# A change to a kernel

A Trainium2 kernel in raw Bass. Each change is traced through the code before it is run; then its result is given, and at the end why.

## The inputs

From the reference program:

~~~python
kernel_name = 'mk_seq_preln_d1_jaxref_r8_d4a0fb'
~~~

The reference program's inputs, by name, type and shape:

~~~text
L0_attn_x: float32 [2, 1024, 128]
L0_attn_Wq: float32 [512, 128]
L0_attn_Wk: float32 [512, 128]
L0_attn_Wv: float32 [1024, 128]
L0_attn_Wg: float32 [1024, 128]
L0_attn_Wo: float32 [128, 1024]
L0_attn_gn_weight: float32 [1024]
L0_attn_gn_bias: float32 [1024]
L0_ffn_centroids: float32 [8, 128]
L0_ffn_ln_g: float32 [8, 128]
L0_ffn_ln_b: float32 [8, 128]
L0_ffn_W1: float32 [8, 128, 512]
L0_ffn_b1: float32 [8, 512]
L0_ffn_W2: float32 [8, 512, 128]
L0_ffn_b2: float32 [8, 128]
~~~

## The kernel

This version passes the check below. Parts that the changes do not touch are left out, as marked.

~~~python
from contextlib import ExitStack
import numpy as np
import concourse.bass as bass
from concourse import mybir
F32 = mybir.dt.float32
F32R = mybir.dt.float32r
I32 = mybir.dt.int32
U32 = mybir.dt.uint32
ALU = mybir.AluOpType
ACT = mybir.ActivationFunctionType
AX = mybir.AxisListType
ds = bass.ds
P = 128
B, T, HID = 2, 1024, 128
H, D, V = 8, 64, 128
NC = T // P
HP = H // 2
E, F = 8, 512
FC = F // P
EPS = 1e-5
# ... lines 21 to 28 stand in the diff
_at = 0
def _col(n):
    global _at
# ... lines 32 to 37 left out
C_KCOS = _col(NC * H * D // 2)
# ... lines 39 to 41 left out
C_SLOT = _col(SLOTS)
C_SLOT_ROW = _col(SLOTS)
C_FIRST = _col(E)
C_STEP = _col(E * NT)
C_TOK = _col(NT)
C_ONES = _col(P)
C_ALL = _at
# ... lines 49 to 75 left out
def preln_retention_moe_kernel(nc, x_in, wqkvg_in, wo_in, gn_in, cen_in, lng_in, lnb_in,
                               w1_in, b1_in, w2_in, b2_in, const_in, out):
    ctx = ExitStack()
    with ctx:
        def sb(name, shape, dt=F32):
            return ctx.enter_context(nc.sbuf_tensor(name, shape, dt))
        def sem(name):
            return ctx.enter_context(nc.semaphore(name))
        bucket = nc.dram_tensor("bucket", (ROWS, ROW), F32, kind="Internal").ap()
        cst = sb("cst", [P, C_ALL])
# ... lines 86 to 93 left out
        lng = sb("lng", [P, E])
        lnb = sb("lnb", [P, E])
        w1 = sb("w1", [P, E * F])
        w2 = sb("w2", [P, E, FC, HID])
        b2_rep = sb("b2_rep", [P, E * HID])
        b1 = sb("b1", [P, E * FC])
# ... lines 100 to 102 left out
        rot_q = sb("rot_q", [P, B, 512])
# ... lines 104 to 107 left out
        prob = sb("prob", [P, B, 2, 512])
        state = sb("state", [P, B, HP * V])
# ... lines 110 to 130 left out
        bankA, bankB, bankC, bankD = [ctx.enter_context(nc.psum_tensor(f"bank{c}", [P, 512], F32)) for c in "ABCD"]
        ring = [bankA, bankD, bankB, bankC]
        bankU = [[ctx.enter_context(nc.psum_tensor(f"bankU{b}{par}", [P, 512], F32)) for par in range(2)] for b in range(B)]
        route = sb("route", [P, 128])
        best, first = [route[:, 2 * k:2 * k + 2] for k in range(2)]
        eq, placed = [route[:, 16 + 16 * k:32 + 16 * k].rearrange("p (b e) -> p b e", b=B) for k in range(2)]
        home_row = route[:, 48:50]
        counts = sb("counts", [P, 2, B * E], F32R)
        chosen_r, before_r = counts[:, 0, :], counts[:, 1, :]
        chosen, before = [counts[:, k, :].bitcast(F32).rearrange("p (b e) -> p b e", b=B) for k in range(2)]
        tri_ones = sb("tri_ones", [P, 2, P], F32R)
        ntile, tile_end, zero8 = [route[0:1, 80 + 8 * k:88 + 8 * k] for k in range(3)]
# ... lines 143 to 153 stand in the diff
        resid = sgf[:, 1536:2048].rearrange("p (r n) -> p r n", r=RING)
        exT = sgf[:, 2048:2048 + 2 * P].rearrange("p (a t) -> p a t", a=2)
        hidT = sgf[:, 2560:3584].rearrange("p (a c t) -> p a c t", a=2, c=FC)
# ... lines 157 to 162 stand in the diff
        kcos_t = cst[:, C_KCOS].rearrange("p (n h d) -> p n h d", n=NC, h=H)
        ksin_t = cst[:, C_KSIN].rearrange("p (n m) -> p n m", n=NC)
        eps_t = cst[:, C_EPS].rearrange("p (n h) -> p n h", n=NC)
        mask_t = cst[:, C_MASK].unsqueeze(1).broadcast_to([P, HP, P])
        def rotated(n, i):
            if i % 2 == 0:
                return rot_q[:, i // 2, :]
            return rot_k[:, ds(n % 2, 1), i // 2, :].rearrange("p a m -> p (a m)")
        def rotated_at(odd, i):
            return rot_k[:, odd, i // 2, :] if i % 2 else rot_q[:, i // 2, :]
# ... lines 173 to 179 left out
        w1_in_sem = sem("w1_in_sem")
        w2_in_sem = sem("w2_in_sem")
        b_in = [sem("b1_in_sem"), sem("b2_in_sem")]
# ... lines 183 to 191 left out
        sc_mm, sc_done = sem("sc_mm"), sem("sc_done")
# ... lines 193 to 196 left out
        wo_mm, x2_done = sem("wo_mm"), sem("x2_done")
        z_var, z_rstd, z_nb, z2_done, rn_done, rs_done = (sem(n) for n in ("z_var", "z_rstd", "z_nb", "z2_done", "rn_done", "rs_done"))
        cen_mm, cen_done = sem("cen_mm"), sem("cen_done")
        x2T_mm, x2T_done, lg_mm, lg_done = sem("x2T_mm"), sem("x2T_done"), sem("lg_mm"), sem("lg_done")
        filled = sem("filled")
        fill_in = [sem(f"fill_in{n}") for n in range(NC)]
        pay_out = [sem(f"pay_out{b}") for b in range(B)]
        dve = sem("dve_chain")
        pool_init, pool_chain = sem("pool_init"), sem("pool_chain")
        chosen_done, rank_mm, rank_read, to_row_done, id_done = (
            sem(n) for n in ("chosen_done", "rank_mm", "rank_read", "to_row_done", "id_done"))
        plan_done = sem("plan_done")
        e_in = [sem(f"e_in{i}") for i in range(LOADS)]
        e_out = [sem(f"e_out{i}") for i in range(RING)]
        totals_mm = sem("totals_mm")
# ... lines 212 to 217 stand in the diff
            def load_experts():
                sp.dma_start(w1[:, :], w1_in).then_inc(w1_in_sem, 16)
                sp.dma_start(w2[:, :, :, :], w2_in).then_inc(w2_in_sem, 16)
                sp.dma_start(b1[:, :], b1_in).then_inc(b_in[0], 16)
                sp.dma_start(b2_rep[:, :], b2_in.partition_broadcast(P)).then_inc(b_in[1], 16)
            def load_keys_table(n0, n1, done):
                for cols in (C_KCOS, C_KSIN):
                    w = (cols.stop - cols.start) // NC
                    s = slice(cols.start + n0 * w, cols.start + n1 * w)
                    sp.dma_start(cst[:, s], const_in[:, s]).then_inc(done, 16)
            x_rows = x_in.rearrange("b (n p) d -> p b n d", p=P)
            sp.dma_start(x_all[:, :, 0, :], x_rows[:, :, 0, :]).then_inc(x_in_sem[0], 16)
            for i, s in enumerate(W_PARTS):
                sp.dma_start(w_raw[:, s], wqkvg_in[:, s]).then_inc(w_in[i], 16)
                if i == 0:
                    sp.dma_start(cst[:, C_ID], const_in[:, C_ID]).then_inc(id_in, 16)
                elif i == 1:
                    sp.dma_start(x_all[:, :, 1, :], x_rows[:, :, 1, :]).then_inc(x_in_sem[1], 16)
            sp.dma_start(cst[:, P:C_KCOS.start], const_in[:, P:C_KCOS.start]).then_inc(c_in[0], 16)
            load_keys_table(0, 1, c_in[0])
            for b in range(B):
                sp.dma_start(x_all[:, b, 2:NC, :], x_rows[:, b, 2:NC, :]).then_inc(x_in_sem[2], 16)
            sp.dma_start(cst[:, C_MASK.start:C_ALL], const_in[:, C_MASK.start:C_ALL]).then_inc(c_in[1], 16)
            sp.dma_start(gn[:, :, :], gn_in).then_inc(small_in, 16)
            sp.dma_start(cen[:, :], cen_in).then_inc(small_in, 16)
            sp.dma_start(lng[:, :], lng_in).then_inc(small_in, 16)
            sp.dma_start(lnb[:, :], lnb_in).then_inc(small_in, 16)
            sp.dma_start(wo[:, :, :], wo_in).then_inc(wo_in_sem, 16)
            load_keys_table(1, 2, k_in[0])
            load_keys_table(2, NC, k_in[1])
            sp.wait_ge(filled, 1)
            blocks = bucket[0:E * NTOK, :].rearrange("(e n p r) c -> p e n (r c)", e=E, n=NC, p=P)
            fill_row = fill[:, :].unsqueeze(1)
            for n in range(NC):
                if n == 2:
                    load_experts()
# ... lines 254 to 267 stand in the diff
            def link(ins):
                chain["n"] += 1
                ins.then_inc(pool_chain, 1)
                pool.wait_ge(pool_chain, chain["base"] + chain["n"])
# ... lines 272 to 275 left out
            last_row = pool.to_reg(ROWS - 1)
            last_token = pool.to_reg(NTOK - 1)
            def rstd(out_ap, in_ap):
                return pool.tensor_tensor(out_ap, in_ap, half_row[:, 0:in_ap.shape[1]], ALU.pow)
            def rstd_heads(n, b):
                pool.wait_ge(u_var, 2 * n + b + 1)
                link(rstd(rs_u[:, b, :], ve_u[:, b, :]))
                pool.tensor_tensor(nb_u[:, b, :], mean_u[:, b, :], rs_u[:, b, :], ALU.mult).then_inc(u_rstd, 1)
            def rotate(n, i):
                pool.wait_ge(rot_mul, 4 * n + i + 1)
                pool.tensor_tensor(rotated(n, i), rotated(n, i), rot_sin[:, i % 2, :], ALU.add).then_inc(rot_add, 1)
# ... lines 287 to 294 left out
            def rows_ready(n):
                pool.wait_ge(to_row_done, n + 1)
                pool.wait_ge(rn_done, n + 1)
                pool.wait_ge(rs_done, n + 1)
                pool.wait_ge(id_done, n + 1)
            def to_bucket():
                for b in range(B):
                    pool.indirect_dma_start(out=bucket, in_=rows[:, b, :], in_offset=None,
                                            out_offset=bass.IndirectOffsetOnAxis(ap=to_row[:, b:b + 1], axis=0),
                                            bounds_check=last_row, oob_is_err=False).then_inc(pay_out[b], 16)
# ... lines 305 to 312 left out
            def add_rows(n, stored):
# ... lines 314 to 318 left out
                pool.tensor_tensor(rows[:, :, 0:HID], x2[:, :, :], z2[:, :, :], ALU.add).then_inc(rs_done, 1)
            def step(n, prev2, prev):
# ... lines 321 to 325 left out
                if prev:
                    gate(n - 1, 2)
                    if prev2:
                        rows_ready(n - 2)
                    gate(n - 1, 3)
                if prev2:
                    to_bucket()
                rstd_heads(n, 0)
                rstd_heads(n, 1)
# ... lines 335 to 348 stand in the diff
                rows_ready(n - 1)
                to_bucket()
                rstd_tokens(n)
                add_rows(n, True)
                pool.wait_ge(fill_in[n], 32)
                rows_ready(n)
                to_bucket()
            def rstd_x(i, c):
                pool.wait_ge(x_var, i + 1)
                link(rstd(rs_x[:, c], ve_x[:, c]))
                pool.tensor_tensor(nb_x[:, c], mean_x[:, c], rs_x[:, c], ALU.mult).then_inc(x_nb, 1)
# ... lines 360 to 363 left out
            pool.tensor_tensor(w_lo[:, values], w_raw[:, values], w_hi[:, values].bitcast(F32), ALU.subtract).then_inc(v_lo_done, 1)
# ... lines 365 to 375 left out
                step(n, True, True)
                assert chain["n"] == links, chain["n"]
# ... lines 378 to 392 stand in the diff
                act.wait_ge(xT_mm, n)
                if isinstance(n, int) and n == 1:
                    act.wait_ge(x_nb, 2)
                for b in range(B):
                    a = act.activation(xn[:, b, :], x_all[:, b, ds(n, 1), :].rearrange("p a d -> p (a d)"), ACT.Identity,
                                       scale=rs_x[:, ds(n * B + b, 1)], bias=nb_x[:, ds(n * B + b, 1)])
                a.then_inc(xn_done, 1)
            def x_high(n):
                act.wait_ge(xT_mm, n + 1)
                act.activation(xT_hi[:, :, :].rearrange("p b t -> p (b t)"), bankU[0][1][:, 0:B * P], ACT.Copy).then_inc(xT_hi_done, 1)
            def normalise_heads(n, b, heads):
                act.wait_ge(u_rstd, 2 * n + b + 1)
                for h in heads:
                    a = act.activation(z[:, b, h * V:(h + 1) * V], bankU[b][h % 2][:, (h // 2) * V:(h // 2 + 1) * V], ACT.Identity,
                                       scale=rs_u[:, b, h:h + 1], bias=nb_u[:, b, h:h + 1])
# ... lines 408 to 415 left out
            def weigh_heads(n, j):
                act.wait_ge(zT_mm, 4 * n + 1 + j)
                for h in (2 * j, 2 * j + 1):
                    a = act.activation(yT[:, h, :], bankU[j // 2][j % 2][:, (h % 2) * 256:(h % 2) * 256 + 256], ACT.Identity,
                                       scale=gn[:, 0, h:h + 1], bias=gn[:, 1, h:h + 1])
# ... lines 421 to 434 left out
            def step(n, prev, next2):
# ... lines 436 to 445 left out
                if prev:
                    copy_x2(n - 1, bankU[0][0])
                normalise_heads(n, 1, range(HP, H)).then_inc(z_done, 1)
                if prev:
                    copy_v(n + 1, 2, v_high_done)
                    copy_v(n + 1, 3, v_high_done)
                    if next2:
                        x_high(n + 2)
# ... lines 454 to 471 stand in the diff
                act.wait_ge(w_in[i], 16)
                act.activation(w_hi[:, s], w_raw[:, s], ACT.Copy).then_inc(w_hi_done, 1)
                if i == 0:
                    x_high(0)
                elif i == 2:
# ... lines 477 to 488 left out
            with act.Fori(2, NC - 2) as n:
                step(n, True, True)
# ... lines 491 to 508 stand in the diff
                fetch_weights(k + 2)
        @block.tensor
        def _(pe):
# ... lines 512 to 515 left out
            def x_turn(n):
                pe.wait_ge(xn_done, n + 1)
                for b in range(B):
                    mm = pe.transpose(bankU[0][1][:, b * P:(b + 1) * P], xn[:, b, :], ident)
                mm.then_inc(xT_mm, 1)
# ... lines 521 to 555 left out
            def turn_z(n, logits_read, has_x):
# ... lines 557 to 559 left out
                for j in range(4):
                    if j == 0 and logits_read is not None:
                        pe.wait_ge(lg_done, logits_read)
                    if j == 1 and has_x:
                        pe.wait_ge(xT_lo_done, n + 3)
                    for h in (2 * j, 2 * j + 1):
                        for b in range(B):
                            c = (h % 2) * 256 + b * P
                            mm = pe.transpose(bankU[j // 2][j % 2][:, c:c + P], z[:, b, h * V:(h + 1) * V], ident)
                    mm.then_inc(zT_mm, 1)
            def turn_qk(n, odd):
                for i in range(4):
                    pe.wait_ge(rot_add, 4 * n + i + 1)
                    pe.wait_ge(v_low_done if i < 2 else v_high_done, 2 * n + i % 2 + 1)
# ... lines 574 to 582 stand in the diff
                pe.wait_ge(qkT_done[b], 2 * n + 2)
                for h in range(H):
# ... lines 585 to 587 left out
                    mm = pe.matmul(ring[2 * b + par][:, p * P:(p + 1) * P], k, q, start=True, stop=True)
                    if h >= H - 2:
                        mm.then_inc(sc_mm, 1)
            def project_out_pair(n, j):
                pe.wait_ge(y_dve, j + 1)
                for h in (2 * j, 2 * j + 1):
                    for b in range(B):
                        mm = pe.matmul([bankC, bankU[0][0]][b][:, 0:HID], yT[:, h, b * P:(b + 1) * P], wo[:, h, :],
                                       start=(h == 0), stop=(h == H - 1))
                return mm
            def project_out(n):
                pe.wait_ge(y_done, 4 * n + 4)
                for b in range(B):
                    for h in range(H):
                        mm = pe.matmul(bankA[:, b * HID:(b + 1) * HID], yT[:, h, b * P:(b + 1) * P], wo[:, h, :],
                                       start=(h == 0), stop=(h == H - 1))
                mm.then_inc(wo_mm, 1)
            def retain(n, b, prev):
                pe.wait_ge(sc_done, 4 * n + 2 * b + 2)
                if prev:
                    pe.wait_ge(za_done, 4 * n - 2 + 2 * b)
                    pe.wait_ge(st_done, 2 * n - 1 + b)
                if prev:
                    for p in range(HP):
                        for par in range(2):
                            hs = slice(par * D, (par + 1) * D)
                            pe.matmul(bankU[b][par][:, p * V:(p + 1) * V], qkT[hs, 2 * b, p * P:(p + 1) * P],
                                      state[hs, b, p * V:(p + 1) * V], start=p == 0, stop=False, skip_group_check=True)
                for p in range(HP):
                    for par in range(2):
                        h = 2 * p + par
                        mm = pe.matmul(bankU[b][par][:, p * V:(p + 1) * V], prob[:, b, par, p * P:(p + 1) * P],
                                       v_sb[:, b, h * V:(h + 1) * V], start=not prev, stop=True, skip_group_check=True)
                mm.then_inc(u_mm, 1)
# ... lines 622 to 638 left out
            def step(n, odd, prev2, prev, next2):
# ... lines 640 to 655 left out
                if prev:
                    pe.wait_ge(z_done, 2 * n + 1)
                    turn_x2(n - 1, bankU[0][0])
                project_v(n + 1, prev, True)
                if prev:
                    logits(n - 1, bankU[0][0])
                if next2:
                    pe.wait_ge(z_done, 2 * n + 1)
                    x_turn(n + 2)
                turn_qk(n + 1, 1 - odd)
# ... lines 666 to 700 stand in the diff
            pe.wait_ge(w_lo_done, 3)
            project_qk(0, sg_done, [1, 2, 3, 4])
# ... lines 703 to 709 left out
            pe.matmul(bankU[0][0][:, 256:256 + E], cst[:, C_ONES], cen[:, :], start=True, stop=True).then_inc(cen_mm, 1)
# ... lines 711 to 713 left out
            with pe.Fori(1, NC // 2 - 1) as m:
                for odd in range(2):
# ... lines 716 to 749 stand in the diff
                    mm = pe.matmul(bankU[1][k % 2][:, 0:HID], hidT[:, k % 2, c, :], w2_cur[:, k % RING, c * HID:(c + 1) * HID],
                                   start=(c == 0), stop=(c == FC - 1))
# ... lines 752 to 764 stand in the diff
            def link(ins):
                chain["n"] += 1
                ins.then_inc(dve, 1)
                eng.wait_ge(dve, chain["base"] + chain["n"])
            def merge_stats(st, mean, tmp):
                eng.tensor_tensor(tmp[0], st[:, :, 1], st[:, :, 4], ALU.subtract)
                eng.tensor_tensor(tmp[1], st[:, :, 2], st[:, :, 5], ALU.add)
                link(eng.tensor_tensor(tmp[2], st[:, :, 1], st[:, :, 4], ALU.add))
                eng.tensor_scalar(mean, tmp[2], -0.5, None, ALU.mult)
                link(eng.tensor_tensor(tmp[0], tmp[0], tmp[0], ALU.mult))
                link(eng.scalar_tensor_tensor(out=tmp[1], in0=tmp[0], scalar=P / 4.0, in1=tmp[1], op0=ALU.mult, op1=ALU.add))
            def x_low(n):
                eng.wait_ge(xT_hi_done, n + 1)
                eng.tensor_tensor(xT_lo[:, :, :].rearrange("p b t -> p (b t)"), bankU[0][1][:, 0:B * P],
                                  xT_hi[:, :, :].rearrange("p b t -> p (b t)").bitcast(F32), ALU.subtract).then_inc(xT_lo_done, 1)
# ... lines 780 to 807 left out
            def normalise_heads(n, b, heads):
                eng.wait_ge(u_rstd, 2 * n + b + 1)
                for h in heads:
                    ins = eng.tensor_scalar(z[:, b, h * V:(h + 1) * V], bankU[b][h % 2][:, (h // 2) * V:(h // 2 + 1) * V],
                                            rs_u[:, b, h:h + 1], nb_u[:, b, h:h + 1], ALU.mult, ALU.add)
                ins.then_inc(z_dve, 1)
            def state_add(n, b, has_prev):
                eng.wait_ge(st_mm, 2 * n + b + 1)
                bank = [bankB, bankC][b]
                if has_prev:
                    ins = eng.tensor_tensor(state[:, b, :], bank[:, :], state[:, b, :], ALU.add)
                else:
                    ins = eng.tensor_copy(state[:, b, :], bank[:, :])
                ins.then_inc(st_done, 1)
# ... lines 822 to 824 left out
            def copy_qk(n):
                for i in range(2):
                    eng.wait_ge(qkT_mm, 4 * n + i + 1)
# ... lines 828 to 840 stand in the diff
                with nc.allow_low_precision(reason="a sum of whole numbers below 2 ** 24, one of them not zero"):
                    eng.tensor_reduce(to_row[:, :], placed, AX.X, ALU.add).then_inc(to_row_done, 1)
            def choose(n):
                eng.wait_ge(lg_done, n + 1)
                link(eng.tensor_tensor(before_r[:, 0:E], before[:, 1, :], chosen[:, 1, :], ALU.add))
                link(eng.tensor_reduce(best, logit[:, :, :], AX.X, ALU.max))
                link(eng.tensor_tensor(eq, logit[:, :, :], per_token(best, E), ALU.is_ge))
                link(eng.tensor_tensor(eq, eq, cst[:, C_FIRST].unsqueeze(1).broadcast_to([P, B, E]), ALU.mult))
                link(eng.tensor_reduce(first, eq, AX.X, ALU.max))
                eng.tensor_scalar(home_row, first, -float(NTOK), float(E * NTOK), ALU.mult, ALU.add)
                link(eng.tensor_tensor(chosen_r.rearrange("p (b e) -> p b e", b=B), eq, per_token(first, E), ALU.is_equal))
                eng.tensor_tensor(before_r[:, E:2 * E], before[:, 0, :], chosen[:, 0, :], ALU.add).then_inc(chosen_done, 1)
                eng.wait_ge(chosen_done, n + 1)
            def mask_scores(n):
                for i in range(4):
                    eng.wait_ge(sc_mm, 4 * n + i + 1)
                    eng.tensor_tensor(prob[:, i // 2, i % 2, :].rearrange("p (h n) -> p h n", h=HP),
                                      ring[i][:, :].rearrange("p (h n) -> p h n", h=HP), mask_t, ALU.mult).then_inc(sc_done, 1)
            def token_stats(n):
                eng.wait_ge(x2_done, n + 1)
                for b in range(B):
                    ins = eng.bn_stats(st_z[:, b, :], x2[:, b, :])
# ... lines 863 to 890 left out
            def step(n, prev2, prev, next2):
# ... lines 892 to 914 left out
                    x_low(n + 2)
                if prev:
# ... lines 917 to 928 stand in the diff
                choose(n - 1)
                gate(n, 0)
                normalise_tokens(n - 1)
                gate(n, 1)
                place_tokens(n - 1, bankA, True)
# ... lines 934 to 942 left out
            def x_stats(i, n0, n1):
                eng.wait_ge(x_in_sem[i], [16, 16, 16 * B][i])
                for n in range(n0, n1):
                    for b in range(B):
                        ins = eng.bn_stats(st_x[:, n * B + b, :], x_all[:, b, n, :])
# ... lines 948 to 951 left out
            def normalise_first():
                eng.wait_ge(x_nb, 1)
                for b in range(B):
                    ins = eng.tensor_scalar(xn[:, b, :], x_all[:, b, 0, :], rs_x[:, b:b + 1], nb_x[:, b:b + 1], ALU.mult, ALU.add)
# ... lines 956 to 979 left out
            eng.scalar_tensor_tensor(out=centred[:, :], in0=bankU[0][0][:, 256:256 + E], scalar=-1.0 / HID, in1=cen[:, :],
                                     op0=ALU.mult, op1=ALU.add).then_inc(cen_done, 1)
# ... lines 982 to 987 left out
                step(n, True, True, True)
                assert chain["n"] == links, chain["n"]
# ... lines 990 to 1019 stand in the diff
                if k >= 2:
                    eng.wait_ge(y_mm, k - 1)
                eng.wait_ge(h_mm, k + 1)
# ... lines 1023 to 1031 stand in the diff
                eng.wait_ge(resid_done, k + 1)
                if k >= RING:
                    eng.wait_ge(e_out[k % RING], 16 * (k // RING))
                eng.tensor_tensor(eout[:, k % RING, :], bankU[1][k % 2][:, 0:HID], resid[:, k % RING, :], ALU.add).then_inc(eo_done, 1)
# ... lines 1036 to 1048 stand in the diff
    from concourse.bass_utils import run_bass_kernel_spmd
    def a(v):
        return np.asarray(v)
    c = np.ascontiguousarray
    ins = {
        "x": c(a(L0_attn_x)),
        "wqkvg": c(np.concatenate([a(w) for w in (L0_attn_Wg, L0_attn_Wq, L0_attn_Wk, L0_attn_Wv)], 0).T),
        "wo": c(a(L0_attn_Wo).reshape(HID, H, V).transpose(2, 1, 0)),
# ... lines 1057 to 1072 left out
~~~

## The check

Each version is built for the chip and then run in the instruction-level simulator with its race detector on. The run must end, and the outputs must be finite and agree with the reference within bounds. A version can fail by a data race, a semaphore race, a deadlock, NaN or inf, wrong values, a read of memory that it has not written, or a refusal by the build. The simulator fills memory that was never written with NaN and refuses most reads of bytes that still belong to an earlier tile.

## Change 1, to the kernel above

~~~diff
--- before.py
+++ after.py
@@ -21,8 +21,10 @@
 NTOK = B * T
 NT = NTOK // P
 SLOTS = NT + E - 1
+EARLY = NT - 2 * B - (E - 1)
+LATE = SLOTS - EARLY
 RING = 4
-LOADS = 8
+LOADS = 11
 ROW = 2 * HID + 8
 ROWS = E * NTOK + (SLOTS - NT) * P
 W_PARTS = (slice(0, 512), slice(512, 1024), slice(1024, 2048), slice(2048, 3072))
@@ -143,11 +145,15 @@
         to_row = sb("to_row", [P, B], U32)
         plan = rot_sin[0:1, :, :].rearrange("p a n -> p (a n)")
         over = plan[:, 0:E * NT].rearrange("p (e j) -> p e j", e=E)
-        below = plan[:, 128:128 + SLOTS * E].rearrange("p (k e) -> p k e", e=E)
-        below2 = plan[:, 320:320 + SLOTS * (E - 1)].rearrange("p (k e) -> p k e", e=E - 1)
-        passed, begun, ahead, home = [plan[:, 512 + 32 * k:512 + 32 * k + SLOTS] for k in range(4)]
+        below = plan[:, 128:128 + LATE * E].rearrange("p (k e) -> p k e", e=E)
+        below2 = plan[:, 320:320 + LATE * (E - 1)].rearrange("p (k e) -> p k e", e=E - 1)
+        passed, begun, ahead, home = [plan[:, 512 + 32 * k:512 + 32 * k + LATE] for k in range(4)]
         expert_i = sb("expert_i", [1, SLOTS], I32)
         row_i = sb("row_i", [1, SLOTS], I32)
+        early_end = route[0:1, 104:105 + E]
+        early_done = route[0:1, 114:114 + E]
+        left, step_back = [route[0:1, 52 + 8 * k:60 + 8 * k] for k in range(2)]
+        late_row = plan[:, 704:704 + LATE]
         sgf = sg[:, :, :, :].rearrange("p a h n -> p (a h n)")
         erow = w_raw[:, 0:LOADS * ROW].rearrange("p (r n) -> p r n", r=LOADS)
         eout = sgf[:, 1024:1536].rearrange("p (r n) -> p r n", r=RING)
@@ -157,6 +163,15 @@
         w1_cur = qkT[:, 0:2, :]
         w2_cur = v_sb[:, :, :].rearrange("p b (r n) -> p (b r) n", n=F)
         b1_cur = sb("b1_cur", [P, RING, FC])
+        early_w = cst[:, C_KCOS.start:C_KCOS.start + 2 * EARLY * F].rearrange("p (i a n) -> p i a n", i=2, a=EARLY)
+        early_b1 = sb("early_b1", [P, EARLY, FC])
+        early_xT = state[:, :, :].rearrange("p b n -> p (b n)")[:, 0:EARLY * P].rearrange("p (a t) -> p a t", a=EARLY)
+        early_resid = rot_q[:, :, :].rearrange("p b n -> p (b n)")[:, 0:EARLY * HID].rearrange("p (a d) -> p a d", a=EARLY)
+        prob_flat = prob[:, :, :, :].rearrange("p b r n -> p (b r n)")
+        early_hid = prob_flat[:, 0:2 * F].rearrange("p (a c t) -> p a c t", a=2, c=FC)
+        early_out = prob_flat[:, 2 * F:2 * F + EARLY * HID].rearrange("p (a d) -> p a d", a=EARLY)
+        early_y_bank = [bankU[1][1], bankU[0][0], bankB, bankC, bankU[1][1]]
+        early_h_bank = [bankU[0][1], bankU[1][0]]
         ident = cst[:, C_ID]
         cos_t = cst[:, C_COS].rearrange("p (n d) -> p n d", d=D)
         sin_t = cst[:, C_SIN].rearrange("p (n d) -> p n d", d=D)
@@ -212,6 +227,11 @@
         ezT_mm, exT_done, w1_done, w2_done, h_mm, hid_part, hid_done = (
             sem(n) for n in ("ezT_mm", "exT_done", "w1_done", "w2_done", "h_mm", "hid_part", "hid_done"))
         y_mm, eo_done, resid_done = (sem(n) for n in ("y_mm", "eo_done", "resid_done"))
+        early_plan, totals_read = sem("early_plan"), sem("totals_read")
+        early_zT, early_xT_done, early_w_done, early_h, early_hid_done = (
+            sem(n) for n in ("early_zT", "early_xT_done", "early_w_done", "early_h", "early_hid_done"))
+        early_y, early_resid_done, early_out_done, early_stored = (
+            sem(n) for n in ("early_y", "early_resid_done", "early_out_done", "early_stored"))
         block = ctx.enter_context(nc.Block())
         @block.sync
         def _(sp):
@@ -254,14 +274,24 @@
                 sp.dma_start(blocks[:, :, n, :], fill_row.broadcast_to([P, E, 2 * ROW])).then_inc(fill_in[n], 16)
             sp.dma_start(bucket[E * NTOK:ROWS, :].rearrange("(k p) c -> p k c", p=P),
                          fill_row[:, :, 0:ROW].broadcast_to([P, SLOTS - NT, ROW])).then_inc(fill_in[NC - 1], 16)
+            def load_rows(g):
+                r = sp.value_load(row_i[0:1, g:g + 1], min_val=0, max_val=ROWS - P)
+                sp.dma_start(erow[:, g % LOADS, :], bucket[ds(r, P), :]).then_inc(e_in[g % LOADS], 16)
+            sp.wait_ge(early_plan, 1)
+            for b in range(B):
+                sp.wait_ge(pay_out[b], 16 * (NC - 2))
+            for g in range(EARLY):
+                load_rows(g)
             sp.wait_ge(plan_done, 1)
             for b in range(B):
                 sp.wait_ge(pay_out[b], 16 * NC)
-            for k in range(SLOTS):
-                if k >= LOADS:
-                    sp.wait_ge(e_out[(k - LOADS) % RING], 16 * ((k - LOADS) // RING + 1))
-                r = sp.value_load(row_i[0:1, k:k + 1], min_val=0, max_val=ROWS - P)
-                sp.dma_start(erow[:, k % LOADS, :], bucket[ds(r, P), :]).then_inc(e_in[k % LOADS], 16)
+            for g in range(EARLY, SLOTS):
+                k = g - LOADS - EARLY
+                if k >= 0:
+                    sp.wait_ge(e_out[k % RING], 16 * (k // RING + 1))
+                elif g == LOADS:
+                    sp.wait_ge(early_stored, 16 * EARLY)
+                load_rows(g)
         @block.gpsimd
         def _(pool):
             chain = {"base": 0, "n": 0}
@@ -335,14 +365,24 @@
                 if prev:
                     rstd_tokens(n - 1)
                     add_rows(n - 1, prev2)
+            def early_rows(a):
+                if a == 0:
+                    pool.wait_ge(early_plan, 1)
+                    pool.wait_ge(b_in[1], 16)
+                e = pool.value_load(expert_i[0:1, a:a + 1], min_val=0, max_val=E - 1)
+                pool.wait_ge(e_in[a], 16)
+                pool.tensor_tensor(early_resid[:, a, :], erow[:, a, 0:HID], b2_rep[:, ds(e * HID, HID)],
+                                   ALU.add).then_inc(early_resid_done, 1)
             def last_step():
                 n = NC - 1
                 for j in range(4):
                     gate(n - 1, j)
+                rows_ready(n - 2)
+                to_bucket()
                 rstd_heads(n, 0)
                 rstd_heads(n, 1)
-                rows_ready(n - 2)
-                to_bucket()
+                for a in range(EARLY):
+                    early_rows(a)
                 rstd_tokens(n - 1)
                 add_rows(n - 1, True)
                 pool.wait_ge(fill_in[n - 1], 16)
@@ -378,15 +418,22 @@
             chain.update(base=(NC - 4) * links + base, n=0)
             step(NC - 2, True, True)
             last_step()
-            for k in range(SLOTS):
+            def store(rows_out, g):
+                return pool.indirect_dma_start(out=out.rearrange("b t d -> (b t) d"), in_=rows_out, in_offset=None,
+                                               out_offset=bass.IndirectOffsetOnAxis(
+                                                   ap=erow[:, g % LOADS, 2 * HID:2 * HID + 1].bitcast(U32), axis=0),
+                                               bounds_check=last_token, oob_is_err=False)
+            for a in range(EARLY):
+                pool.wait_ge(early_out_done, a + 1)
+                store(early_out[:, a, :], a).then_inc(early_stored, 16)
+            for k in range(LATE):
+                g = EARLY + k
                 pool.wait_ge(eo_done, k + 1)
-                pool.wait_ge(e_in[k % LOADS], 16 * (k // LOADS + 1))
-                pool.indirect_dma_start(out=out.rearrange("b t d -> (b t) d"), in_=eout[:, k % RING, :], in_offset=None,
-                                        out_offset=bass.IndirectOffsetOnAxis(
-                                            ap=erow[:, k % LOADS, 2 * HID:2 * HID + 1].bitcast(U32), axis=0),
-                                        bounds_check=last_token, oob_is_err=False).then_inc(e_out[k % RING], 16)
+                pool.wait_ge(e_in[g % LOADS], 16 * (g // LOADS + 1))
+                store(eout[:, k % RING, :], g).then_inc(e_out[k % RING], 16)
+            pool.wait_ge(early_stored, 16 * EARLY)
             for j in range(RING):
-                pool.wait_ge(e_out[j], 16 * len(range(j, SLOTS, RING)))
+                pool.wait_ge(e_out[j], 16 * len(range(j, LATE, RING)))
         @block.scalar
         def _(act):
             def normalise_x(n):
@@ -454,18 +501,51 @@
                     copy_logits(n - 1, bankU[0][0])
                     copy_qk(n + 1, 0)
                 copy_qk(n + 1, 1)
+            def early_weights(a, e):
+                act.activation(early_w[:, 0, a, :], w1[:, ds(e * F, F)], ACT.Copy)
+                act.activation(early_b1[:, a, :], b1[:, ds(e * FC, FC)], ACT.Copy)
+                act.activation(early_w[:, 1, a, :], w2[:, :, :, :].rearrange("p e c d -> p (e c d)")[:, ds(e * F, F)],
+                               ACT.Copy).then_inc(early_w_done, 1)
+            def early_input(a, e):
+                act.wait_ge(early_zT, a + 1)
+                act.activation(early_xT[:, a, :], bankD[:, (a % 4) * P:(a % 4 + 1) * P], ACT.Identity,
+                               scale=lng[:, ds(e, 1)], bias=lnb[:, ds(e, 1)]).then_inc(early_xT_done, 1)
+            def early_hidden(a):
+                act.wait_ge(early_h, a + 1)
+                if a >= 2:
+                    act.wait_ge(early_y, a - 1)
+                for c in range(FC):
+                    ins = act.activation(early_hid[:, a % 2, c, :], early_h_bank[a % 2][:, c * P:(c + 1) * P], ACT.Relu,
+                                         bias=early_b1[:, a, c:c + 1])
+                ins.then_inc(early_hid_done, 1)
             def last_step():
                 n = NC - 1
                 for j in range(4):
                     weigh_heads(n - 1, j)
+                act.wait_ge(early_plan, 1)
+                for w in (w1_in_sem, w2_in_sem, b_in[0]):
+                    act.wait_ge(w, 16)
+                experts = []
+                for a in range(EARLY):
+                    experts.append(act.value_load(expert_i[0:1, a:a + 1], min_val=0, max_val=E - 1))
+                for a in range(3):
+                    early_weights(a, experts[a])
                 normalise_heads(n, 0, range(H)).then_inc(z_done, 1)
                 copy_x2(n - 1, bankB)
                 normalise_heads(n, 1, range(0, H, 2)).then_inc(z_done, 1)
                 copy_logits(n - 1, bankB)
+                for a in range(4):
+                    early_input(a, experts[a])
                 for j in range(4):
                     weigh_heads(n, j)
+                for a in range(3, EARLY):
+                    early_weights(a, experts[a])
                 copy_x2(n, bankB)
                 copy_logits(n, bankB)
+                early_hidden(0)
+                early_input(4, experts[4])
+                for a in range(1, EARLY):
+                    early_hidden(a)
             act.wait_ge(pool_init, 2)
             act.activation(b1_cur[:, 0, :], half_row[:, 0:FC], ACT.Silu)
             for i, s in enumerate(W_PARTS):
@@ -491,18 +571,16 @@
             step(NC - 2, True, False)
             last_step()
             act.wait_ge(plan_done, 1)
-            for w in (w1_in_sem, w2_in_sem, b_in[0]):
-                act.wait_ge(w, 16)
             def fetch_weights(k):
                 j = k % RING
-                e = act.value_load(expert_i[0:1, k:k + 1], min_val=0, max_val=E - 1)
+                e = act.value_load(expert_i[0:1, EARLY + k:EARLY + k + 1], min_val=0, max_val=E - 1)
                 act.activation(w1_cur[:, j % 2, :], w1[:, ds(e * F, F)], ACT.Copy)
                 act.activation(b1_cur[:, j, :], b1[:, ds(e * FC, FC)], ACT.Copy).then_inc(w1_done, 1)
                 act.activation(w2_cur[:, j, :], w2[:, :, :, :].rearrange("p e c d -> p (e c d)")[:, ds(e * F, F)],
                                ACT.Copy).then_inc(w2_done, 1)
             fetch_weights(0)
             fetch_weights(1)
-            for k in range(SLOTS - 2):
+            for k in range(LATE - 2):
                 if k >= 2:
                     act.wait_ge(y_mm, k - 1)
                 act.wait_ge(h_mm, k + 1)
@@ -574,9 +652,9 @@
                     for p in range(HP):
                         mm = pe.transpose(ring[i][:, p * P:(p + 1) * P], rotated_at(odd, i)[:, p * P:(p + 1) * P], ident)
                     mm.then_inc(qkT_mm, 1)
-            def rank_tokens(n, bank):
+            def rank_tokens(n, bank, at=0):
                 pe.wait_ge(chosen_done, n + 1)
-                o = bank[:, 0:B * E]
+                o = bank[:, at:at + B * E]
                 pe.matmul(o, tri_ones[:, 0, :], chosen_r, start=True, stop=False)
                 pe.matmul(o, tri_ones[:, 1, :], before_r, start=False, stop=True).then_inc(rank_mm, 1)
             def scores(n, b):
@@ -666,35 +744,77 @@
             def spare_matmuls(count):
                 for _ in range(count):
                     pe.matmul(bankD[:, 0:P], ident, cst[:, C_TRI], start=True, stop=True)
+            def totals(o):
+                for i, r in enumerate((before_r, chosen_r)):
+                    mm = pe.matmul(o, tri_ones[:, 1, :], r[:, (B - 1) * E:B * E], start=(i == 0), stop=(i == 1))
+                mm.then_inc(totals_mm, 1)
+            def early_turn(a):
+                pe.wait_ge(e_in[a], 16)
+                if a >= 4:
+                    pe.wait_ge(early_xT_done, 4)
+                pe.transpose(bankD[:, (a % 4) * P:(a % 4 + 1) * P], erow[:, a, HID:2 * HID], ident).then_inc(early_zT, 1)
+            def early_first(a):
+                pe.wait_ge(early_w_done, a + 1)
+                pe.wait_ge(early_xT_done, a + 1)
+                if a >= 2:
+                    pe.wait_ge(early_hid_done, a - 1)
+                for c in range(FC):
+                    mm = pe.matmul(early_h_bank[a % 2][:, c * P:(c + 1) * P], early_w[:, 0, a, c * P:(c + 1) * P], early_xT[:, a, :],
+                                   start=True, stop=True)
+                mm.then_inc(early_h, 1)
+            def early_second(a):
+                pe.wait_ge(early_hid_done, a + 1)
+                if a == 1:
+                    pe.wait_ge(x2_done, NC)
+                elif a == 2:
+                    pe.wait_ge(lg_done, NC)
+                elif a == 3:
+                    pe.wait_ge(totals_read, 2)
+                elif a == 4:
+                    pe.wait_ge(early_out_done, 1)
+                for c in range(FC):
+                    mm = pe.matmul(early_y_bank[a][:, 0:HID], early_hid[:, a % 2, c, :], early_w[:, 1, a, c * HID:(c + 1) * HID],
+                                   start=(c == 0), stop=(c == FC - 1))
+                mm.then_inc(early_y, 1)
             def last_step():
                 n = NC - 1
                 scores(n, 0)
                 scores(n, 1)
                 turn_z(n - 1, n - 1, False)
+                pe.wait_ge(sc_done, 4 * n + 1)
+                rank_tokens(n - 2, bankA, 256)
+                totals(bankA[:, 256 + B * E:256 + B * E + E])
                 retain(n, 0, True)
+                retain(n, 1, True)
+                pe.wait_ge(rank_read, n - 1)
+                pe.wait_ge(totals_read, 1)
+                project_out(n - 1)
                 pe.wait_ge(sc_done, 4 * n + 4)
-                rank_tokens(n - 2, bankC)
-                retain(n, 1, True)
-                pe.wait_ge(sc_done, 4 * n + 1)
-                project_out(n - 1)
-                pe.wait_ge(sc_done, 4 * n + 3)
                 spare_matmuls(2)
                 turn_x2(n - 1, bankB)
                 spare_matmuls(2)
                 logits(n - 1, bankB)
-                spare_matmuls(5)
+                for a in range(4):
+                    early_turn(a)
                 turn_z(n, n - 1, False)
                 rank_tokens(n - 1, bankA)
-                pe.wait_ge(rank_read, n - 1)
                 for j in range(4):
                     mm = project_out_pair(n, j)
                 mm.then_inc(wo_mm, 1)
+                early_turn(4)
                 pe.wait_ge(lg_done, n)
-                spare_matmuls(2)
                 turn_x2(n, bankB)
-                spare_matmuls(2)
                 logits(n, bankB)
-                spare_matmuls(7)
+                early_first(0)
+                early_first(1)
+                rank_tokens(n, bankA)
+                totals(bankC[:, 0:E])
+                early_second(0)
+                for a in range(1, EARLY):
+                    if a + 1 < EARLY:
+                        early_first(a + 1)
+                    early_second(a)
+                spare_matmuls(4)
             pe.wait_ge(id_in, 16)
             x_turn(0)
             project_g(0, False)
@@ -716,34 +836,39 @@
                     step(2 * m + odd, odd, True, True, True)
             step(NC - 2, 0, True, True, False)
             last_step()
-            pe.wait_ge(x2_done, NC)
-            rank_tokens(NC - 1, bankA)
-            for i, a in enumerate((before_r, chosen_r)):
-                mm = pe.matmul(bankC[:, 0:E], tri_ones[:, 1, :], a[:, (B - 1) * E:B * E], start=(i == 0), stop=(i == 1))
-            mm.then_inc(totals_mm, 1)
-            spare_matmuls(36)
             pe.wait_ge(rank_read, NC)
             def turn_rows(k):
-                pe.wait_ge(e_in[k % LOADS], 16 * (k // LOADS + 1))
+                g = EARLY + k
+                pe.wait_ge(e_in[g % LOADS], 16 * (g // LOADS + 1))
                 if k >= 2:
                     pe.wait_ge(exT_done, k - 1)
-                pe.transpose([bankA, bankB][k % 2][:, 0:P], erow[:, k % LOADS, HID:2 * HID], ident).then_inc(ezT_mm, 1)
+                elif k == 1:
+                    pe.wait_ge(early_out_done, 3)
+                pe.transpose([bankA, bankB][k % 2][:, 0:P], erow[:, g % LOADS, HID:2 * HID], ident).then_inc(ezT_mm, 1)
             def first_layer(k):
                 pe.wait_ge(w1_done, k + 1)
                 pe.wait_ge(exT_done, k + 1)
                 if k >= 2:
                     pe.wait_ge(hid_done, k - 1)
+                elif k == 1:
+                    pe.wait_ge(early_hid_done, EARLY)
+                else:
+                    pe.wait_ge(early_out_done, 2)
                 for c in range(FC):
                     mm = pe.matmul(bankU[0][k % 2][:, c * P:(c + 1) * P], w1_cur[:, k % 2, c * P:(c + 1) * P], exT[:, k % 2, :],
                                    start=True, stop=True)
                 mm.then_inc(h_mm, 1)
             def second_layer(k):
                 pe.wait_ge(w2_done, k + 1)
-                last = k == SLOTS - 1
+                last = k == LATE - 1
                 if not last:
                     pe.wait_ge(hid_done, k + 1)
                 if k >= 2:
                     pe.wait_ge(eo_done, k - 1)
+                elif k == 1:
+                    pe.wait_ge(early_out_done, EARLY)
+                else:
+                    pe.wait_ge(early_hid_done, 4)
                 for c in range(FC):
                     if last:
                         pe.wait_ge(hid_part, c + 1)
@@ -752,13 +877,13 @@
                 mm.then_inc(y_mm, 1)
             turn_rows(0)
             turn_rows(1)
-            for k in range(SLOTS):
+            for k in range(LATE):
                 first_layer(k)
-                if k + 2 < SLOTS:
+                if k + 2 < LATE:
                     turn_rows(k + 2)
                 if k >= 1:
                     second_layer(k - 1)
-            second_layer(SLOTS - 1)
+            second_layer(LATE - 1)
         @block.vector
         def _(eng):
             chain = {"base": 0, "n": 0}
@@ -828,13 +953,13 @@
                     eng.tensor_copy(qkT[:, i, :], ring[i][:, :]).then_inc(qkT_done[0], 1)
             def per_token(ap, n):
                 return ap.unsqueeze(2).broadcast_to([P, B, n])
-            def place_tokens(n, bank, stored=False):
+            def place_tokens(n, bank, stored=False, at=0):
                 if stored:
                     for b in range(B):
                         eng.wait_ge(pay_out[b], 16 * n)
                 eng.wait_ge(rank_mm, n + 1)
                 for b in range(B):
-                    ins = eng.scalar_tensor_tensor(out=placed[:, b, :], in0=bank[:, b * E:(b + 1) * E], scalar=home_row[:, b:b + 1],
+                    ins = eng.scalar_tensor_tensor(out=placed[:, b, :], in0=bank[:, at + b * E:at + (b + 1) * E], scalar=home_row[:, b:b + 1],
                                                    in1=chosen[:, b, :], op0=ALU.add, op1=ALU.mult)
                 ins.then_inc(rank_read, 1)
                 eng.wait_ge(rank_read, n + 1)
@@ -917,12 +1042,41 @@
                     choose(n - 1)
                 else:
                     copy_qk(n + 1)
+            def plan_early(total):
+                full = plan[:, 0:E * (NT - 2 * B)].rearrange("p (e j) -> p e j", e=E)
+                eng.wait_ge(totals_mm, 1)
+                eng.tensor_tensor(full, total.unsqueeze(2).broadcast_to([1, E, NT - 2 * B]),
+                                  cst[0:1, C_STEP].rearrange("p (e j) -> p e j", e=E)[:, :, 1:NT - 2 * B + 1],
+                                  ALU.is_ge).then_inc(totals_read, 1)
+                eng.wait_ge(totals_read, 1)
+                link(eng.tensor_reduce(ntile, full, AX.X, ALU.add))
+                link(eng.tensor_tensor_scan(tile_end, ntile, zero8, 0.0, ALU.add, ALU.add))
+                link(eng.tensor_scalar(early_end[:, 1:E + 1], tile_end, float(EARLY), None, ALU.min))
+                eng.tensor_tensor(early_done, early_end[:, 1:E + 1], early_end[:, 0:E], ALU.subtract)
+                under, under2 = below[:, 0:EARLY, :], below2[:, 0:EARLY, :]
+                link(eng.tensor_tensor(under, early_end[:, 1:E + 1].unsqueeze(1).broadcast_to([1, EARLY, E]),
+                                       cst[0:1, C_SLOT][:, 0:EARLY].unsqueeze(2).broadcast_to([1, EARLY, E]), ALU.is_le))
+                eng.tensor_tensor(under2, under[:, :, 0:E - 1], early_done[:, 0:E - 1].unsqueeze(1).broadcast_to([1, EARLY, E - 1]), ALU.mult)
+                link(eng.tensor_reduce(passed[:, 0:EARLY], under, AX.X, ALU.add))
+                link(eng.tensor_reduce(begun[:, 0:EARLY], under2, AX.X, ALU.add))
+                link(eng.scalar_tensor_tensor(out=ahead[:, 0:EARLY], in0=begun[:, 0:EARLY], scalar=-float(P),
+                                              in1=cst[0:1, C_SLOT_ROW][:, 0:EARLY], op0=ALU.mult, op1=ALU.add))
+                eng.scalar_tensor_tensor(out=row_i[:, 0:EARLY], in0=passed[:, 0:EARLY], scalar=float(NTOK), in1=ahead[:, 0:EARLY],
+                                         op0=ALU.mult, op1=ALU.add)
+                eng.tensor_copy(expert_i[:, 0:EARLY], passed[:, 0:EARLY]).then_inc(early_plan, 1)
+                eng.scalar_tensor_tensor(out=late_row, in0=early_done[:, 0:1].broadcast_to([1, LATE]), scalar=float(P),
+                                         in1=cst[0:1, C_SLOT_ROW][:, 0:LATE], op0=ALU.mult, op1=ALU.add)
+            def finish_early(a):
+                eng.wait_ge(early_y, a + 1)
+                eng.wait_ge(early_resid_done, a + 1)
+                eng.tensor_tensor(early_out[:, a, :], early_y_bank[a][:, 0:HID], early_resid[:, a, :], ALU.add).then_inc(early_out_done, 1)
             def last_step():
                 n = NC - 1
                 mask_scores(n)
+                place_tokens(n - 2, bankA, at=256)
+                plan_early(bankA[0:1, 256 + B * E:256 + B * E + E])
                 head_stats(n, 0)
                 head_stats(n, 1)
-                place_tokens(n - 2, bankC)
                 add_residual(n - 1)
                 token_stats(n - 1)
                 normalise_heads(n, 1, range(1, H, 2))
@@ -990,30 +1144,37 @@
             chain.update(base=(NC - 4) * links + base, n=0)
             step(NC - 2, True, True, False)
             last_step()
-            eng.wait_ge(totals_mm, 1)
-            link(eng.tensor_tensor(over, bankC[0:1, 0:E].unsqueeze(2).broadcast_to([1, E, NT]),
-                                   cst[0:1, C_STEP].rearrange("p (e j) -> p e j", e=E), ALU.is_gt))
+            finish_early(0)
+            eng.wait_ge(totals_mm, 2)
+            eng.tensor_tensor(over, bankC[0:1, 0:E].unsqueeze(2).broadcast_to([1, E, NT]),
+                              cst[0:1, C_STEP].rearrange("p (e j) -> p e j", e=E), ALU.is_gt).then_inc(totals_read, 1)
+            eng.wait_ge(totals_read, 2)
             link(eng.tensor_reduce(ntile, over, AX.X, ALU.add))
-            link(eng.tensor_tensor_scan(tile_end, ntile, zero8, 0.0, ALU.add, ALU.add))
-            link(eng.tensor_tensor(below, tile_end.unsqueeze(1).broadcast_to([1, SLOTS, E]),
-                                   cst[0:1, C_SLOT].unsqueeze(2).broadcast_to([1, SLOTS, E]), ALU.is_le))
-            eng.tensor_tensor(below2, below[:, :, 0:E - 1], ntile[:, 0:E - 1].unsqueeze(1).broadcast_to([1, SLOTS, E - 1]), ALU.mult)
+            eng.tensor_tensor(step_back[:, 0:E - 1], ntile[:, 0:E - 1], early_done[:, 1:E], ALU.subtract)
+            link(eng.tensor_tensor(left, ntile, early_done, ALU.subtract))
+            link(eng.tensor_tensor_scan(tile_end, left, zero8, 0.0, ALU.add, ALU.add))
+            link(eng.tensor_tensor(below, tile_end.unsqueeze(1).broadcast_to([1, LATE, E]),
+                                   cst[0:1, C_SLOT][:, 0:LATE].unsqueeze(2).broadcast_to([1, LATE, E]), ALU.is_le))
+            eng.tensor_tensor(below2, below[:, :, 0:E - 1], step_back[:, 0:E - 1].unsqueeze(1).broadcast_to([1, LATE, E - 1]), ALU.mult)
             link(eng.tensor_reduce(passed, below, AX.X, ALU.add))
             eng.tensor_reduce(begun, below2, AX.X, ALU.add)
             link(eng.tensor_scalar(home, passed, float(E - 1), float(NTOK), ALU.min, ALU.mult))
-            link(eng.scalar_tensor_tensor(out=ahead, in0=begun, scalar=-float(P), in1=cst[0:1, C_SLOT_ROW], op0=ALU.mult, op1=ALU.add))
-            link(eng.tensor_tensor(row_i[:, :], ahead, home, ALU.add))
-            eng.tensor_scalar(expert_i[:, :], passed, float(E - 1), None, ALU.min).then_inc(plan_done, 1)
+            link(eng.scalar_tensor_tensor(out=ahead, in0=begun, scalar=-float(P), in1=late_row, op0=ALU.mult, op1=ALU.add))
+            link(eng.tensor_tensor(row_i[:, EARLY:SLOTS], ahead, home, ALU.add))
+            eng.tensor_scalar(expert_i[:, EARLY:SLOTS], passed, float(E - 1), None, ALU.min).then_inc(plan_done, 1)
+            for a in range(1, EARLY):
+                finish_early(a)
             eng.wait_ge(b_in[1], 16)
             def take_rows(k):
-                e = eng.value_load(expert_i[0:1, k:k + 1], min_val=0, max_val=E - 1)
+                g = EARLY + k
+                e = eng.value_load(expert_i[0:1, g:g + 1], min_val=0, max_val=E - 1)
                 eng.wait_ge(ezT_mm, k + 1)
                 eng.tensor_scalar(exT[:, k % 2, :], [bankA, bankB][k % 2][:, 0:P], lng[:, ds(e, 1)], lnb[:, ds(e, 1)],
                                   ALU.mult, ALU.add).then_inc(exT_done, 1)
                 if k >= RING:
                     eng.wait_ge(eo_done, k - 3)
-                eng.wait_ge(e_in[k % LOADS], 16 * (k // LOADS + 1))
-                eng.tensor_tensor(resid[:, k % RING, :], erow[:, k % LOADS, 0:HID], b2_rep[:, ds(e * HID, HID)],
+                eng.wait_ge(e_in[g % LOADS], 16 * (g // LOADS + 1))
+                eng.tensor_tensor(resid[:, k % RING, :], erow[:, g % LOADS, 0:HID], b2_rep[:, ds(e * HID, HID)],
                                   ALU.add).then_inc(resid_done, 1)
             def hidden(k):
                 eng.wait_ge(w1_done, k + 1)
@@ -1023,9 +1184,9 @@
                 for c in range(FC):
                     ins = eng.tensor_scalar(hidT[:, k % 2, c, :], bankU[0][k % 2][:, c * P:(c + 1) * P],
                                             b1_cur[:, k % RING, c:c + 1], 0.0, ALU.add, ALU.max)
-                    if k == SLOTS - 1:
+                    if k == LATE - 1:
                         ins.then_inc(hid_part, 1)
-                if k < SLOTS - 1:
+                if k < LATE - 1:
                     ins.then_inc(hid_done, 1)
             def finish(k):
                 eng.wait_ge(y_mm, k + 1)
@@ -1036,13 +1197,13 @@
             eng.wait_ge(plan_done, 1)
             for k in range(2):
                 take_rows(k)
-            for k in range(SLOTS):
+            for k in range(LATE):
                 hidden(k)
-                if k + 2 < SLOTS:
+                if k + 2 < LATE:
                     take_rows(k + 2)
                 if k >= 1:
                     finish(k - 1)
-            finish(SLOTS - 1)
+            finish(LATE - 1)
 def kernel(L0_attn_x, L0_attn_Wq, L0_attn_Wk, L0_attn_Wv, L0_attn_Wg, L0_attn_Wo, L0_attn_gn_weight, L0_attn_gn_bias,
            L0_ffn_centroids, L0_ffn_ln_g, L0_ffn_ln_b, L0_ffn_W1, L0_ffn_b1, L0_ffn_W2, L0_ffn_b2):
     import concourse.bacc as bacc
~~~

### Trace

1. Hunks in order.
 - Constants: EARLY = 16 - 4 - 7 = 5, LATE = 18, LOADS = 11.
 - Scratch: `below`, `below2` and `passed`..`home` shrink to LATE. `early_end`, `early_done`, `left`, `step_back` go in `route`, `late_row` in `plan`.
 - Aliases: `early_w` on `cst`, `early_xT` on `state`, `early_resid` on `rot_q`, `early_hid` and `early_out` on `prob`. `early_b1` is new.
 - New semaphores.
 - SP loads 5 tiles before `plan_done`.
 - Pool: `early_rows`, earlier `to_bucket`, early stores.
 - ACT: early weights, inputs, hidden layers.
 - PE: `rank_tokens` gets `at`; `totals`, `early_turn`, `early_first`, `early_second`; the `last_step` order changes.
 - DVE: `place_tokens` gets `at`; `plan_early`, `finish_early`, and a late plan with `left`.

2. Does every early slot hold a full tile? Chunks 0 to 5 hold 1536 = 12 * 128 tokens. Eight remainders sum to a multiple of 128 below 1024, so at most 7 tiles are lost and at least 5 are full. `totals` runs with `chosen_r` and `before_r` of chunk 5, so the counts match `pay_out` at 16 * 6 = 96. The number is right.

3. Late row arithmetic. `late_row` is 128k + 128*ed[0]. `begun` sums ntile[i] - ed[i+1] over the experts passed. The result is 128*(k - sum of left before e + ed[e]), the wanted row. At k = 17 with all tokens on expert 7, the local tile is 22 and 2048 + 896 rows hold 23 tiles. In bounds.

4. Scratch overlap. `route` uses 52:60, 60:68, 80:104, 104:113, 114:122: disjoint. In `plan`, `below` is 128:272, `below2` 320:446, `home` 608:626, `late_row` 704:722: disjoint. `early_end[:, 0:E]` reads column 104, which no printed line writes; `zero8` beside it needs zeros too, and the initialising lines are left out. That point stays open.

5. Alias lifetimes. `early_xT` is written after `early_zT`, and PE issues `early_turn` after both `retain` calls, so `state` has been read. `early_hid` follows `early_h`, also after `retain`, so `prob` is free. `early_resid` follows `early_plan`, which follows `totals_mm`, after the last `turn_qk` in PE order. `erow` takes 11 * 264 = 2904 of the 3072 columns. `early_w` takes 5120 columns from `C_KCOS.start`; the width of `C_KSIN` is left out.

6. Can SP's wait at 96 be met by chunk 6's increments? Pool runs `to_bucket()` for chunk 5, then `early_rows(a)`, which waits `e_in[a]`, which SP raises only after passing 96. `to_bucket` for chunk 6 comes later. The wait on `e_in[a]` closes it.

7. Slot reuse on SP. g = 5..10 fill slots 5 to 10. g = 11 waits `early_stored` 80, so slots 0 to 4 are read out. g = 16 is k = 0, slot 5, waiting `e_out[0]` 16, the store of g = 5. g = 22 is k = 6 and waits `e_out[2]` 32. Sound.

8. Deadlock check. `early_second(3)` waits `totals_read` 2; DVE gives it after `finish_early(0)`, which needs `early_y` 1, issued earlier on PE. `early_turn(4)` waits `early_xT_done` 4, which ACT raises before `weigh_heads(7)`. `early_first(4)` needs `early_input(4)`, issued between `early_hidden(0)` and `early_hidden(1)`; `early_first(2)` needs only `early_hid_done` 1. No cycle appears.

9. Late bank handovers. `turn_rows(1)` takes bankB after `early_out_done` 3; `first_layer(0)` takes bankU00 after 2, `first_layer(1)` bankU01 after `early_hid_done` 5; `second_layer(0)` takes bankU10 after 4 hidden tiles, `second_layer(1)` bankU11 after `early_out_done` 5. Each matches its reader.

10. bankA in the new `last_step`, n = 7. PE waits `sc_done` 29, so the mask read of bankA is over. It issues `rank_tokens(5, bankA, 256)` into columns 256:272, raising `rank_mm` to 6, then at once `totals(bankA[:, 272:280])`. DVE's `place_tokens(5, bankA, at=256)` waits `rank_mm` 6 and then reads bankA[:, 256:272]. Does anything put that read after the totals matmuls? `totals_mm` is waited only inside `plan_early`, later on DVE. `mask_scores(7)` needs `sc_mm` 32, given before `turn_z`. So PE may write bankA while DVE reads it, in all four quadrants.

11. The bytes differ, but the Trainium skill's PSUM page says TensorE writing and VectorE reading one bank in one quadrant collide even at disjoint columns, and that a guard must go by bank and quadrant. The kernel itself waits on `rank_read` and `totals_read` before `project_out(n - 1)` writes bankA[:, 0:256], columns disjoint from 256:280. The same care is missing between `rank_mm` and `totals`.

12. bankD has the same shape. PE runs `early_turn(0)`..`early_turn(3)` into four quarters of bankD, each raising `early_zT`, with a wait on `early_xT_done` only at `a >= 4`. ACT's `early_input(0)` waits `early_zT` 1 and reads bankD[:, 0:128]. `early_turn(1)` to `early_turn(3)` wait only on `e_in`. Once the rows have landed, PE writes bankD[:, 128:256] beside the ACT read; nothing orders the two.

13. By contrast, `early_turn(4)` waits for four ACT reads, and `spare_matmuls(4)` on bankD follows `early_first(4)`, which waits `early_xT_done` 5. Both are ordered, so the gap is confined to the first four turns and to the bankA totals.

14. Weighing. Row arithmetic, slot reuse, aliases and waits hold as far as printed. Two places leave a PE write and a reader of the same bank unordered: bankA between `rank_tokens` and `totals`, met first, and bankD in the early transposes. In bankA the three remaining masks probably delay DVE past the totals, yet no semaphore says so; in bankD an overlap in time is likely. The forecast is a PSUM bank conflict. The doubt is whether the detector counts disjoint columns of one bank; the unwritten-looking `early_end[0]` is a lesser risk.

Verdict before the run: it fails with a data race (chance of passing: 42 in 100).

### Result

The version failed with a data race.

~~~text
PsumBankConflict: PSUM bank conflict (core 0): DVE READ(bankA) and the earlier PE WRITE(bankA) both use PSUM bank 0, partitions 0-31, and nothing orders them: the earlier instruction is PE instruction #1223 and engine DVE is only synchronized with PE instructions through #1221.
Prior Instruction I-3275 :  PE Matmult out=[dt.float32@bankA_set+272:[[512, 128], [1, 8]]] in=[dt.float32r@counts_set+8:[[32, 128], [1, 8]], dt.float32r@tri_ones_set+128:[[256, 128], [1, 128]]] start_tensor_calc=False stop_tensor_calc=True tile_size=(128, 128) tile_position=(0, 0)  update:S[totals_mm]++1
Current Instruction I-4459 : DVE TensorScalarPtr wait:S[rank_mm]>=6 out=[dt.float32@route_set+32:[[128, 128], [1, 8]]] in=[dt.float32@bankA_set+256:[[512, 128], [1, 8]], dt.float32@route_set+48:[[128, 128], [1, 1]], dt.float32@counts_set:[[32, 128], [1, 8]]] op0=AluOpType.add reverse0=False op1=AluOpType.mult reverse1=False apply_transpose=False is_tensor_scalar_addr=False is_scalar_tensor_tensor=True is_tensor_tensor_scan=False negate_second_output=False 
~~~

## Trying a fix

Step 10 found this: PE #1223, I-3275, is the `totals` write at bankA+272, and I-4459 is DVE's read at bankA+256 behind `rank_mm` 6, which synchronizes it only through #1221. `rank_read` 6 must precede `totals`. Step 12's bankD slip is mended too: ACT waits for four transposes.

~~~diff
--- before.py
+++ after.py
@@ -508,5 +508,5 @@
                                ACT.Copy).then_inc(early_w_done, 1)
             def early_input(a, e):
-                act.wait_ge(early_zT, a + 1)
+                act.wait_ge(early_zT, max(a + 1, 4))
                 act.activation(early_xT[:, a, :], bankD[:, (a % 4) * P:(a % 4 + 1) * P], ACT.Identity,
                                scale=lng[:, ds(e, 1)], bias=lnb[:, ds(e, 1)]).then_inc(early_xT_done, 1)
@@ -784,4 +784,5 @@
                 pe.wait_ge(sc_done, 4 * n + 1)
                 rank_tokens(n - 2, bankA, 256)
+                pe.wait_ge(rank_read, n - 1)
                 totals(bankA[:, 256 + B * E:256 + B * E + E])
                 retain(n, 0, True)
~~~

With n = 7, `place_tokens(5)` raises `rank_read` to 6 before PE reaches `totals`, and it needs only `rank_mm` 6 and work PE has already issued, so no cycle arises. The four early transposes wait on no ACT read, so `early_zT` 4 is reachable; the fifth waits for `early_xT_done` 4. What remains is a second fault behind the first, such as the unprinted initial value of `early_end[0]`, the width of the `early_w` alias or an order in a left-out line. Chance of passing: 77 in 100.

The patched version passed the check.

The run confirms that the two waits, tested together, pass; it was not run on a chip, and the bankD hunk alone is not proven. The patch cures the fault. It gives up overlap: `totals` and `retain(n, 0, True)` wait for DVE's read, and ACT's first input for four turns. "must precede" is too strong: `totals` may come before the rank if it waits for `chosen_done`. "needs only" rests partly on DVE's left-out lines.

## Why change 1 failed

The deciding rule is the message's: two engines in one bank and quadrant with nothing ordering them conflict; the Trainium skill's PSUM page says that two such accesses at once collide even at disjoint columns.

Before the change the rank of chunk 5 went to bankC. PE's printed lines wrote that bank next in `project_out_pair`, after `pe.wait_ge(rank_read, n - 1)`, and the totals came after `last_step`.

The page says a real overlap on a chip raises an error and spoils data. No run shows how often the two would overlap.

The trace in hindsight. The forecast was right. Step 10 decided it and step 11 supplied the rule. The result settles step 14's doubt: the detector does count disjoint columns of one bank.

Step 8 is false in "`early_first(2)` needs only `early_hid_done` 1": it also waits `early_w_done` 3 and `early_xT_done` 3. Step 10 is false in "`totals_mm` is waited only inside `plan_early`": the code also has `eng.wait_ge(totals_mm, 2)`, later still. Neither changes the finding.

Step 12's bankD gap was not reported by the failing run. The patched version does not have it, as `max(a + 1, 4)` holds ACT until four turns are done. Step 14's "probably delay DVE" and its "an overlap in time is likely" for bankD are guesses. Steps 4 and 5 left points open on left-out lines; the patched version passed with those lines as they were.

To carry over. When a matmul is added into a PSUM bank after the matmul whose semaphore releases a reader of that bank, check that the reader's wait also covers the added write, or that the write waits for the read, by bank and quadrant rather than by columns.
